# A change to a kernel

A Trainium2 kernel in raw Bass. Each change is traced through the code before it is run; then its result is given, and at the end why.

## The inputs

From the reference program:

~~~python
kernel_name = 'mk_conv_preact_d2_conv_nchw64_r2_238195'
~~~

The reference program's inputs, by name, type and shape:

~~~text
x: float32 [4, 32, 128, 128]
L0_conv_W_in: float32 [255, 32]
L0_conv_W_dw: float32 [85, 1, 3, 3]
L0_conv_fft_weight: float32 [85, 1, 1, 8, 5]
L0_conv_W_out: float32 [32, 85]
L1_conv_W_in: float32 [255, 32]
L1_conv_W_dw: float32 [85, 1, 3, 3]
L1_conv_fft_weight: float32 [85, 1, 1, 8, 5]
L1_conv_W_out: float32 [32, 85]
~~~

## The kernel

This version passes the check below.

~~~python
from contextlib import ExitStack
import numpy as np
import concourse.bass as bass
import concourse.mybir as mybir
F32 = mybir.dt.float32
F16 = mybir.dt.float16
I32 = mybir.dt.int32
ALU = mybir.AluOpType
ACT = mybir.ActivationFunctionType
AX = mybir.AxisListType
RMAX = bass.bass_isa.ReduceOp.max
LAYERS = 2
B, C, H, W = 4, 32, 128, 128
HID = 85
P = 8
TH, TW = 8, 16
PIX = TH * TW
STRIPS = H // TH
TPS = W // TW
POS = STRIPS * TPS
SC = TH * (W + 2)
SW = TH * W
GC = B * HID
NT = 3
CH = -(-GC // NT)
CHUNK0 = [min(q * CH, GC - CH) for q in range(NT)]
XS = 16.0
WS = 32.0
BS = 256.0
SS = XS * WS
UNROLL = 2 * TPS
EPS = 1e-5
MAIN, REST = 0, 1
PASSES = [(MAIN, -1), (MAIN, 0), (MAIN, 1), (MAIN, -1), (MAIN, 0), (MAIN, 1), (REST, -1), (REST, 1)]
NPASS = len(PASSES)
GROUPS = [[(0, -1, 0), (0, 0, 0), (0, 1, 0), (1, 0, 0)], [(1, -1, 0), (1, 1, 0), (1, -1, 1), (1, 1, 1)]]
def build(nc, x_in, w_in, w_dw, w_fft, w_out, basis, eye16, eye32, fold, y_out):
    ctx = ExitStack()
    with ctx:
        def sb(name, shape, dt=F32):
            return ctx.enter_context(nc.sbuf_tensor(name, shape, dt))
        def sem(name):
            return ctx.enter_context(nc.semaphore(name))
        x = sb("x", [128, H + 2, W])
        xn = sb("xn", [128, 2, TH + 2, W])
        parts = [sb(f"parts{i}", [128, 2, 3, SC], F16) for i in range(2)]
        stack = [sb(f"stack{i}", [128, 2, B, SC], F16) for i in range(2)]
        bas = sb("bas", [128, 4, 128], F16)
        id16 = sb("id16", [128, 128], F16)
        id32 = sb("id32", [128, 128])
        fold_sb = sb("fold_sb", [P * (P // 2 + 1), 128])
        win = sb("win", [128, 3 * HID])
        wdw = sb("wdw", [128, 9 * HID])
        fft = sb("fft", [P * (P // 2 + 1), HID])
        v32 = sb("v32", [128, 9, HID])
        vh = sb("vh", [128, 9, HID], F16)
        vl = sb("vl", [128, 9, HID], F16)
        wh = sb("wh", [128, 3 * HID], F16)
        wl = sb("wl", [128, 3 * HID], F16)
        amax = sb("amax", [128, 3])
        amaxr = sb("amaxr", [128, 3])
        m2 = sb("m2", [128, 2])
        p2 = sb("p2", [128, 2])
        ip2 = sb("ip2", [128, 2])
        cw = [sb(f"cw{i}", [128, NPASS, HID], F16) for i in range(LAYERS)]
        gw = [sb(f"gw{i}", [128, 2, HID], F16) for i in range(LAYERS)]
        fw = [sb(f"fw{i}", [128, 2, GC], F16) for i in range(LAYERS)]
        weff = [sb(f"weff{i}", [128, HID]) for i in range(LAYERS)]
        wo = [sb(f"wo{i}", [128, NT, 128]) for i in range(LAYERS)]
        gsc = [sb(f"gsc{i}", [128, 1]) for i in range(LAYERS)]
        osc = [sb(f"osc{i}", [128, 1]) for i in range(LAYERS)]
        st = sb("st", [128, 2 * STRIPS, 6])
        mv = sb("mv", [128, 2])
        ve = sb("ve", [128, 1])
        sd = sb("sd", [128, 1])
        nr = sb("nr", [128, 4])
        rstd = sb("rstd", [128, 1])
        xt = sb("xt", [128, 2, 256], F16)
        fh = sb("fh", [128, 2, 128], F16)
        fl = sb("fl", [128, 2, 128], F16)
        g = sb("g", [128, 2, GC])
        y32 = sb("y32", [128, 2, GC])
        yh = sb("yh", [128, 2, GC], F16)
        yl = sb("yl", [128, 2, GC], F16)
        f = sb("f", [128, 2, GC])
        ft = sb("ft", [128, 2, NT * 128])
        def bank(name):
            return ctx.enter_context(nc.psum_tensor(name, [128, 512], F32))
        ps_s = [bank("ps_s0"), bank("ps_s1")]
        ps_g, ps_xt, ps_x, ps_z, ps_ft, ps_o = (bank(n) for n in ("ps_g", "ps_xt", "ps_x", "ps_z", "ps_ft", "ps_o"))
        s_const = sem("s_const")
        s_w = [sem(f"s_w{i}") for i in range(LAYERS)]
        s_wo = sem("s_wo")
        s_x = [sem(f"s_x{i}") for i in range(STRIPS)]
        s_zero = sem("s_zero")
        s_gap = sem("s_gap")
        s_amax = sem("s_amax")
        s_all = sem("s_all")
        s_fold = sem("s_fold")
        s_chain = sem("s_chain")
        s_free = sem("s_free")
        s_cw = sem("s_cw")
        s_var = sem("s_var")
        s_sd = sem("s_sd")
        s_xn = sem("s_xn")
        s_xh = sem("s_xh")
        s_xl = sem("s_xl")
        s_stk = [sem("s_stk0"), sem("s_stk1")]
        s_xtp = sem("s_xtp")
        s_xt = sem("s_xt")
        s_fp = sem("s_fp")
        s_fh = sem("s_fh")
        s_fl = sem("s_fl")
        s_z = sem("s_z")
        s_y = sem("s_y")
        s_yh = sem("s_yh")
        s_yl = sem("s_yl")
        s_gate = sem("s_gate")
        s_gelu = sem("s_gelu")
        s_s = sem("s_s")
        s_f = sem("s_f")
        s_ftp = sem("s_ftp")
        s_ft = sem("s_ft")
        s_o = sem("s_o")
        s_res = sem("s_res")
        s_out = sem("s_out")
        block = ctx.enter_context(nc.Block())
        def need(eng, semaphore, value):
            if not isinstance(value, int) or value > 0:
                eng.wait_ge(semaphore, value)
        LEAD = 4
        FIRST = 4
        ITERS = (POS - LEAD - FIRST) // UNROLL
        TAIL = FIRST + ITERS * UNROLL
        def schedule(eng, step):
            for i in range(-LEAD, FIRST):
                step(i, 0, True)
            with eng.Fori(0, ITERS) as it:
                for i in range(FIRST, FIRST + UNROLL):
                    step(i, it, False)
            for i in range(TAIL, POS + 2):
                step(i, 0, True)
        def live(i, offset, edge):
            return not edge or 0 <= i + offset < POS
        def staged(i):
            return i // TPS + 2, i % TPS - 4
        def store(sp, s):
            sp.wait_ge(s_res, (LAYERS - 1) * POS + (s + 1) * TPS)
            sp.dma_start(y_out[:, s * SW:(s + 1) * SW], x[:, 1 + TH * s:1 + TH * s + TH, :].rearrange("p r w -> p (r w)")).then_inc(s_out, 16)
        @block.sync
        def _(sp):
            def load_weights(l):
                if l:
                    sp.wait_ge(s_free, l)
                for b in range(B):
                    sp.dma_start(win[C * b:C * b + C, :], w_in[l]).then_inc(s_w[l], 16)
                sp.dma_start(wdw[:, :], w_dw[l].partition_broadcast(128)).then_inc(s_w[l], 16)
                sp.dma_start(fft[:, :], w_fft[l]).then_inc(s_w[l], 16)
            load_weights(0)
            sp.dma_start(fold_sb[:, :], fold).then_inc(s_const, 16)
            sp.dma_start(bas[:, :, :], basis).then_inc(s_const, 16)
            sp.dma_start(id16[:, :], eye16).then_inc(s_const, 16)
            sp.dma_start(id32[:, :], eye32).then_inc(s_const, 16)
            for s in range(STRIPS):
                sp.dma_start(x[:, 1 + TH * s:1 + TH * s + TH, :].rearrange("p r w -> p (r w)"), x_in[:, s * SW:(s + 1) * SW]).then_inc(s_x[s], 16)
            sp.wait_ge(s_gap, LAYERS)
            for l in range(LAYERS):
                for b in range(B):
                    lo = b * HID
                    while lo < (b + 1) * HID:
                        q = lo // CH
                        hi = min((b + 1) * HID, (q + 1) * CH)
                        sp.dma_start(wo[l][lo - CHUNK0[q]:hi - CHUNK0[q], q, C * b:C * b + C],
                                     w_out[l][lo - b * HID:hi - b * HID, :]).then_inc(s_wo, 16)
                        lo = hi
            load_weights(1)
            for l in range(LAYERS):
                for s in range(STRIPS):
                    need(sp, s_s, l * POS + (s - 1) * TPS)
                    sp.wait_ge(s_xh, 3 * (l * STRIPS + s + 1))
                    sp.wait_ge(s_xl, 3 * (l * STRIPS + s + 1))
                    for kind in (MAIN, REST):
                        for k, (part, dy, dx) in enumerate(GROUPS[kind]):
                            for b in range(B):
                                sp.dma_start(stack[s % 2][C * k:C * k + C, kind, b, 0:SC - TH * dx],
                                             parts[s % 2][C * b:C * b + C, part, 1 + dy, TH * dx:SC])\
                                    .then_inc(s_stk[s % 2], 16)
                    if l == LAYERS - 1 and s >= 2:
                        store(sp, s - 2)
            for s in (STRIPS - 2, STRIPS - 1):
                store(sp, s)
            sp.wait_ge(s_out, 16 * STRIPS)
        @block.tensor
        def _(pe):
            mm = nc.tensor.matmul
            pe.wait_ge(s_const, 64)
            for l in range(LAYERS):
                pe.wait_ge(s_w[l], 16 * (B + 2))
                need(pe, s_free, l)
                mm(ps_z[:, 0:HID], fold_sb[:, :], fft[:, :], start=True, stop=True).then_inc(s_fold, 1)
            for l in range(LAYERS):
                pe.wait_ge(s_cw, l + 1)
                pe.wait_ge(s_wo, 16 * 12)
                base = l * POS
                def step(i, it, edge, l=l, base=base):
                    n = base + i + UNROLL * it
                    sk = stack[(i // TPS) % 2]
                    s = ps_s[i % 2]
                    def conv(b):
                        for m, (kind, dx) in enumerate(PASSES):
                            col = TH * (1 + TW * (i % TPS) + dx)
                            pix = sk[:, kind, b, col:col + PIX]
                            mm(s[:, HID * b:HID * (b + 1)], pix, cw[l][:, m, :],
                               start=(b == 0 and m == 0), stop=False)
                            if m == 1:
                                for part in range(2):
                                    gate = mm(ps_g[:, HID * b:HID * (b + 1)], pix, gw[l][:, part, :],
                                              start=(b == 0 and part == 0), stop=(b == B - 1 and part == 1))
                        if b == B - 1:
                            gate.then_inc(s_gate, 1)
                    if live(i, 0, edge):
                        if i % TPS == 0:
                            strips = l * (STRIPS // 2) + i // UNROLL + 1 + it
                            pe.wait_ge(s_stk[(i // TPS) % 2], strips * 16 * 8 * B)
                        need(pe, s_f, n - 1)
                        need(pe, s_gelu, n)
                        conv(0)
                    if live(i, 4, edge):
                        if (i + 4) % TPS == 0:
                            strips = l * STRIPS + (i + 4) // TPS + 1 + 2 * it
                            pe.wait_ge(s_xh, 3 * strips)
                            pe.wait_ge(s_xl, 3 * strips)
                        need(pe, s_xt, n + 4)
                        col = TH * (1 + TW * ((i + 4) % TPS))
                        for part in range(2):
                            t = mm(ps_xt[:, 128 * part:128 * part + 128],
                                   parts[((i + 4) // TPS) % 2][:, part, 1, col:col + PIX], id16[:, :],
                                   start=(part == 0), stop=(part == 1))
                        t.then_inc(s_xtp, 1)
                    if live(i, 0, edge):
                        conv(1)
                    if live(i, 3, edge):
                        k = (i + 3) % 2
                        need(pe, s_xt, n + 4)
                        need(pe, s_fh, n + 3)
                        need(pe, s_fl, n + 3)
                        mm(ps_x[:, 0:128], xt[:, k, 0:128], bas[:, 0, :], start=True, stop=False)
                        mm(ps_x[:, 0:128], xt[:, k, 0:128], bas[:, 1, :], start=False, stop=False)
                        mm(ps_x[:, 0:128], xt[:, k, 128:256], bas[:, 0, :], start=False, stop=True).then_inc(s_fp, 1)
                    if live(i, 0, edge):
                        conv(2)
                    if live(i, 2, edge):
                        k = i % 2
                        need(pe, s_fh, n + 3)
                        need(pe, s_fl, n + 3)
                        need(pe, s_y, n + 2)
                        mm(ps_z[:, 0:GC], fh[:, k, :], fw[l][:, 0, :], start=True, stop=False)
                        mm(ps_z[:, 0:GC], fh[:, k, :], fw[l][:, 1, :], start=False, stop=False)
                        mm(ps_z[:, 0:GC], fl[:, k, :], fw[l][:, 0, :], start=False, stop=True).then_inc(s_z, 1)
                    if live(i, 0, edge):
                        conv(3)
                        k = i % 2
                        need(pe, s_yh, n + 1)
                        mm(s[:, 0:GC], bas[:, 2, :], yh[:, k, :], start=False, stop=False)
                        mm(s[:, 0:GC], bas[:, 3, :], yh[:, k, :], start=False, stop=False)
                        need(pe, s_yl, n + 1)
                        mm(s[:, 0:GC], bas[:, 2, :], yl[:, k, :], start=False, stop=True).then_inc(s_s, 1)
                    if live(i, -1, edge):
                        k = (i - 1) % 2
                        need(pe, s_f, n)
                        need(pe, s_ft, n - 1)
                        for q in range(NT):
                            t = nc.tensor.transpose(ps_ft[0:CH, q * 128:(q + 1) * 128],
                                                    f[:, k, CHUNK0[q]:CHUNK0[q] + CH], id32[:, :])
                        t.then_inc(s_ftp, 1)
                    if live(i, -2, edge):
                        k = i % 2
                        need(pe, s_ft, n - 1)
                        need(pe, s_res, n - 2)
                        for q in range(NT):
                            o = mm(ps_o[:, 0:128], wo[l][0:CH, q, :], ft[0:CH, k, q * 128:(q + 1) * 128],
                                   start=(q == 0), stop=(q == NT - 1))
                        o.then_inc(s_o, 1)
                schedule(pe, step)
        @block.scalar
        def _(act):
            for l in range(LAYERS):
                base = l * POS
                act.wait_ge(s_var, l + 1)
                nc.scalar.activation(sd[:, :], ve[:, :], ACT.Sqrt).then_inc(s_sd, 1)
                if l == 0:
                    act.wait_ge(s_zero, 6)
                def hi_part(s, it, dy, l=l):
                    act.wait_ge(s_xn, l * STRIPS + s + 2 * it + 1)
                    if dy == -1:
                        need(act, s_stk[s % 2], (l * (STRIPS // 2) + s // 2 + it) * 16 * 8 * B)
                        need(act, s_xtp, l * POS + (s - 1 + 2 * it) * TPS)
                    nc.scalar.activation(
                        parts[s % 2][:, 0, 1 + dy, TH:TH + SW].rearrange("p (w r) -> p w r", r=TH),
                        xn[:, s % 2, 1 + dy:1 + dy + TH, :].rearrange("p r w -> p w r"),
                        ACT.Copy).then_inc(s_xh, 1)
                for dy in (-1, 0, 1):
                    hi_part(0, 0, dy)
                def step(i, it, edge, l=l, base=base):
                    n = base + i + UNROLL * it
                    if live(i, 4, edge):
                        need(act, s_xtp, n + 5)
                        need(act, s_fp, n + 3)
                        nc.scalar.activation(xt[:, i % 2, :], ps_xt[:, 0:256], ACT.Copy).then_inc(s_xt, 1)
                    if live(i, 3, edge):
                        need(act, s_fp, n + 4)
                        need(act, s_z, n + 2)
                        nc.scalar.activation(fh[:, (i + 3) % 2, :], ps_x[:, 0:128], ACT.Copy,
                                             scale=1.0 / BS).then_inc(s_fh, 1)
                    if live(i, 2, edge):
                        need(act, s_y, n + 3)
                        need(act, s_s, n + 1)
                        nc.scalar.activation(yh[:, i % 2, :], y32[:, i % 2, :], ACT.Copy).then_inc(s_yh, 1)
                    if live(i, 0, edge):
                        need(act, s_gate, n + 1)
                        need(act, s_f, n - 1)
                        nc.scalar.activation(g[:, i % 2, :], ps_g[:, 0:GC], ACT.Gelu,
                                             scale=gsc[l][:, 0:1]).then_inc(s_gelu, 1)
                    if live(i, -1, edge):
                        need(act, s_ftp, n)
                        need(act, s_o, n - 2)
                        nc.scalar.activation(ft[0:CH, (i - 1) % 2, :], ps_ft[0:CH, 0:NT * 128],
                                             ACT.Copy).then_inc(s_ft, 1)
                    s, k = staged(i)
                    if 0 <= k < 3 and (not edge or s < STRIPS):
                        hi_part(s, it, k - 1)
                act.wait_ge(s_cw, l + 1)
                schedule(act, step)
        @block.gpsimd
        def _(pool):
            for l in range(LAYERS):
                nc.gpsimd.memset(wo[l][:, :, :], 0.0).then_inc(s_gap, 1)
            for l in range(LAYERS):
                pool.wait_ge(s_amax, l + 1)
                nc.gpsimd.partition_all_reduce(amaxr[:, :], amax[:, :], 128, RMAX).then_inc(s_all, 1)
        @block.vector
        def _(dve):
            links = [0]
            v = nc.vector
            def link(ins):
                links[0] += 1
                ins.then_inc(s_chain, 1)
                dve.wait_ge(s_chain, links[0])
            for i in range(2):
                v.memset(parts[i][:, :, :, 0:TH], 0.0).then_inc(s_zero, 1)
                v.memset(parts[i][:, :, :, SC - TH:SC], 0.0).then_inc(s_zero, 1)
                v.memset(stack[i][:, REST, :, SC - TH:SC], 0.0).then_inc(s_zero, 1)
            v.memset(x[:, 0, :], 0.0)
            v.memset(x[:, H + 1, :], 0.0)
            def prepare(l):
                v.memset(cw[l][:, :, :], 0.0)
                v.memset(gw[l][:, :, :], 0.0)
                v.memset(fw[l][:, :, :], 0.0)
                link(v.memset(amax[:, :], 0.0))
                dve.wait_ge(s_w[l], 16 * (B + 2))
                v.tensor_reduce(amax[:, 0:1], win[:, :], AX.X, ALU.max, apply_absolute_value=True)
                v.tensor_reduce(amax[:, 1:2], wdw[:, :], AX.X, ALU.max, apply_absolute_value=True)
                v.tensor_reduce(amax[0:40, 2:3], fft[:, :], AX.X, ALU.max,
                                apply_absolute_value=True).then_inc(s_amax, 1)
                dve.wait_ge(s_all, l + 1)
                v.tensor_scalar(m2[:, 0:1], amaxr[:, 0:1], 1e-30, None, ALU.max)
                link(v.scalar_tensor_tensor(m2[:, 1:2], amaxr[:, 1:2], 1e-30, amaxr[:, 2:3], ALU.max, ALU.max))
                link(v.tensor_scalar(p2[:, :].bitcast(I32), m2[:, :].bitcast(I32), 0x7F800000, None,
                                     ALU.bitwise_and))
                link(v.reciprocal(ip2[:, :], p2[:, :]))
                v.tensor_scalar(gsc[l][:, :], p2[:, 0:1], 1.0 / SS, None, ALU.mult)
                v.tensor_scalar(osc[l][:, :], p2[:, 0:1], p2[:, 1:2], 1.0 / SS, ALU.mult, ALU.mult)
                v.tensor_scalar(win[:, :], win[:, :], ip2[:, 0:1], WS, ALU.mult, ALU.mult)
                link(v.tensor_scalar(wdw[:, :], wdw[:, :], ip2[:, 1:2], None, ALU.mult))
                dve.wait_ge(s_fold, l + 1)
                v.tensor_scalar(weff[l][:, :], ps_z[:, 0:HID], ip2[:, 1:2], 1.0 / BS, ALU.mult, ALU.mult)
                v.tensor_copy(wh[:, :], win[:, :])
                link(v.tensor_tensor(v32[:, :, :], wdw[:, :].rearrange("p (t o) -> p t o", t=9),
                                     win[:, None, 0:HID].broadcast_to([128, 9, HID]), ALU.mult))
                v.tensor_tensor(wl[:, :], win[:, :], wh[:, :], ALU.subtract)
                link(v.tensor_copy(vh[:, :, :], v32[:, :, :]))
                link(v.tensor_tensor(vl[:, :, :], v32[:, :, :], vh[:, :, :], ALU.subtract))
                for m, (kind, dx) in enumerate(PASSES):
                    for k, (part, dy, gx) in enumerate(GROUPS[kind]):
                        if abs(dx + gx) > 1:
                            continue
                        rows = slice(C * k, C * k + C)
                        v.tensor_copy(cw[l][rows, m, :], (vl if 3 <= m < 6 else vh)[rows, 3 * (dy + 1) + dx + gx + 1, :])
                for part, src in enumerate((wh, wl)):
                    for group in (1, 3):
                        rows = slice(C * group, C * group + C)
                        v.tensor_copy(gw[l][rows, part, :], src[rows, 2 * HID:3 * HID])
                    for b in range(B):
                        rows = slice(C * b, C * b + C)
                        last = v.tensor_copy(fw[l][rows, part, HID * b:HID * b + HID], src[rows, HID:2 * HID])
                link(last)
                v.memset(m2[:, :], 0.0).then_inc(s_cw, 1)
            def strip_stats(s):
                for h in range(2):
                    row = 1 + TH * s + TH // 2 * h
                    last = v.bn_stats(st[:, 2 * s + h, :], x[:, row:row + TH // 2, :].rearrange("p r w -> p (r w)"))
                return last
            prepare(0)
            v.memset(ve[:, :], 0.0).then_inc(s_free, 1)
            for s in range(STRIPS):
                dve.wait_ge(s_x[s], 16)
                last = strip_stats(s)
            link(last)
            for l in range(LAYERS):
                base = l * POS
                link(v.bn_aggr(mv[:, :], st[:, :, :].rearrange("p a b -> p (a b)")))
                link(v.tensor_scalar(ve[:, :], mv[:, 1:2], EPS, None, ALU.add))
                v.memset(nr[:, 3:4], 0.0).then_inc(s_var, 1)
                dve.wait_ge(s_sd, l + 1)
                link(v.reciprocal(nr[:, 0:1], sd[:, :]))
                link(v.tensor_scalar(nr[:, 1:2], nr[:, 0:1], nr[:, 0:1], ve[:, 0:1], ALU.mult, ALU.mult))
                link(v.tensor_scalar(nr[:, 2:3], nr[:, 1:2], -0.5, 1.5, ALU.mult, ALU.add))
                link(v.tensor_scalar(rstd[:, :], nr[:, 2:3], nr[:, 0:1], XS, ALU.mult, ALU.mult))
                for row in (0, H + 1):
                    last = v.tensor_scalar(x[:, row, :], x[:, row, :], 0.0, mv[:, 0:1], ALU.mult, ALU.add)
                link(last)
                def norm(s, it, l=l):
                    need(dve, s_xl, 3 * (l * STRIPS + s - 1 + 2 * it))
                    v.tensor_scalar(xn[:, s % 2, :, :], x[:, bass.ds(TH * s + 2 * TH * it, TH + 2), :], mv[:, 0:1],
                                    rstd[:, 0:1], ALU.subtract, ALU.mult).then_inc(s_xn, 1)
                def lo_part(s, it, dy, l=l):
                    dve.wait_ge(s_xh, 3 * (l * STRIPS + s + 2 * it) + dy + 2)
                    part = parts[s % 2][:, :, 1 + dy, TH:TH + SW].rearrange("p a (w r) -> p a w r", r=TH)
                    v.tensor_tensor(part[:, 1], xn[:, s % 2, 1 + dy:1 + dy + TH, :].rearrange("p r w -> p w r"),
                                    part[:, 0], ALU.subtract).then_inc(s_xl, 1)
                norm(0, 0)
                for dy in (-1, 0, 1):
                    lo_part(0, 0, dy)
                if l == 0:
                    prepare(1)
                    v.memset(nr[:, 3:4], 0.0).then_inc(s_free, 1)
                def step(i, it, edge, l=l, base=base):
                    n = base + i + UNROLL * it
                    if live(i, -1, edge):
                        k = (i - 1) % 2
                        need(dve, s_s, n)
                        need(dve, s_gelu, n)
                        need(dve, s_ftp, n - 2)
                        v.tensor_tensor(f[:, k, :], ps_s[k][:, 0:GC], g[:, k, :], ALU.mult).then_inc(s_f, 1)
                    if live(i, 3, edge):
                        k = (i + 3) % 2
                        need(dve, s_fh, n + 4)
                        need(dve, s_z, n + 2)
                        v.scalar_tensor_tensor(fl[:, k, :], ps_x[:, 0:128], 1.0 / BS, fh[:, k, :],
                                               ALU.mult, ALU.subtract).then_inc(s_fl, 1)
                    if live(i, 2, edge):
                        k = i % 2
                        need(dve, s_z, n + 3)
                        need(dve, s_yl, n + 1)
                        v.tensor_tensor(y32[:, k, :].rearrange("p (b o) -> p b o", b=B),
                                        ps_z[:, 0:GC].rearrange("p (b o) -> p b o", b=B),
                                        weff[l][:, None, :].broadcast_to([128, B, HID]),
                                        ALU.mult).then_inc(s_y, 1)
                    if live(i, 2, edge):
                        need(dve, s_yh, n + 3)
                        v.tensor_tensor(yl[:, i % 2, :], y32[:, i % 2, :], yh[:, i % 2, :],
                                        ALU.subtract).then_inc(s_yl, 1)
                    if live(i, -2, edge):
                        q = i - 2
                        need(dve, s_o, n - 1)
                        xv = x[:, bass.ds(1 + TH * (q // TPS) + 2 * TH * it, TH),
                               TW * (q % TPS):TW * (q % TPS) + TW].rearrange("p r w -> p w r")
                        v.scalar_tensor_tensor(xv, ps_o[:, 0:128].rearrange("p (w r) -> p w r", r=TH),
                                               osc[l][:, 0:1], xv, ALU.mult, ALU.add).then_inc(s_res, 1)
                    s, k = staged(i)
                    if k >= 0 and (not edge or s < STRIPS):
                        if k == 0:
                            norm(s, it)
                        else:
                            lo_part(s, it, k - 2)
                schedule(dve, step)
                if l + 1 < LAYERS:
                    dve.wait_ge(s_res, base + POS)
                    for s in range(STRIPS):
                        last = strip_stats(s)
                    link(last)
def fourier():
    yy, xx = np.meshgrid(np.arange(P), np.arange(P), indexing="ij")
    comps, sources, seen = [], [], set()
    for kh in range(P):
        for kw in range(P // 2 + 1):
            if (kh, kw) in seen:
                continue
            mirror = ((-kh) % P, (-kw) % P)
            seen |= {(kh, kw), mirror}
            theta = 2 * np.pi * (kh * yy + kw * xx) / P
            src = [(kh, kw), mirror] if kw in (0, P // 2) else [(kh, kw)]
            if mirror == (kh, kw):
                comps.append(np.cos(theta) / P)
                sources.append(src[:1])
            else:
                for wave in (np.cos(theta), np.sin(theta)):
                    comps.append(wave * np.sqrt(2) / P)
                    sources.append(src)
    assert len(comps) == P * P
    return np.stack([c.reshape(-1) for c in comps], 1), sources
def constants():
    basis, sources = fourier()
    full = np.zeros((PIX, PIX))
    for pix in range(PIX):
        c, r = divmod(pix, TH)
        full[pix, (c // P) * P * P:(c // P + 1) * P * P] = basis[r * P + c % P]
    full *= BS
    packed = np.zeros((128, 4, 128), np.float16)
    for k, m in enumerate((full, full.T)):
        packed[:, 2 * k] = m.astype(np.float16)
        packed[:, 2 * k + 1] = (m - packed[:, 2 * k].astype(np.float64)).astype(np.float16)
    fold = np.zeros((P * (P // 2 + 1), 128), np.float32)
    for k, src in enumerate(sources):
        for kh, kw in src:
            fold[kh * (P // 2 + 1) + kw, [k, P * P + k]] += 1.0 / len(src)
    return {"basis": packed, "eye16": np.eye(128, dtype=np.float16), "eye32": np.eye(128, dtype=np.float32),
            "fold": fold}
def kernel(**inputs):
    import concourse.bacc as bacc
    from concourse.bass_utils import run_bass_kernel_spmd
    arrays = {"x": np.ascontiguousarray(np.asarray(inputs["x"]).reshape(B * C, H * W))}
    for l in range(LAYERS):
        raw = {k: np.asarray(inputs[f"L{l}_conv_{k}"]) for k in ("W_in", "W_dw", "fft_weight", "W_out")}
        arrays[f"w_in{l}"] = np.ascontiguousarray(raw["W_in"].T)
        arrays[f"w_dw{l}"] = np.ascontiguousarray(raw["W_dw"].reshape(HID, 9).T.reshape(9 * HID))
        arrays[f"w_fft{l}"] = np.ascontiguousarray(raw["fft_weight"].reshape(HID, -1).T)
        arrays[f"w_out{l}"] = np.ascontiguousarray(raw["W_out"].T)
    arrays.update(constants())
    nc = bacc.Bacc("TRN2", target_bir_lowering=False, num_devices=1)
    ap = {k: nc.dram_tensor("in_" + k, a.shape, mybir.dt.from_np(a.dtype), kind="ExternalInput").ap()
          for k, a in arrays.items()}
    y = nc.dram_tensor("out_y", (B * C, H * W), F32, kind="ExternalOutput").ap()
    per_layer = [[ap[f"{k}{l}"] for l in range(LAYERS)] for k in ("w_in", "w_dw", "w_fft", "w_out")]
    build(nc, ap["x"], *per_layer, ap["basis"], ap["eye16"], ap["eye32"], ap["fold"], y)
    got = run_bass_kernel_spmd(nc, [{"in_" + k: a for k, a in arrays.items()}], core_ids=[0])
    return got.results[0]["out_y"].reshape(B, C, H, W)
~~~

## The check

Each version is built for the chip and then run in the instruction-level simulator with its race detector on. The run must end, and the outputs must be finite and agree with the reference within bounds. A version can fail by a data race, a semaphore race, a deadlock, NaN or inf, wrong values, a read of memory that it has not written, or a refusal by the build. The simulator fills memory that was never written with NaN and refuses most reads of bytes that still belong to an earlier tile.

## Change 1, to the kernel above

~~~diff
--- before.py
+++ after.py
@@ -5,6 +5,7 @@
 F32 = mybir.dt.float32
 F16 = mybir.dt.float16
 I32 = mybir.dt.int32
+F32R = mybir.dt.float32r
 ALU = mybir.AluOpType
 ACT = mybir.ActivationFunctionType
 AX = mybir.AxisListType
@@ -33,6 +34,7 @@
 MAIN, REST = 0, 1
 PASSES = [(MAIN, -1), (MAIN, 0), (MAIN, 1), (MAIN, -1), (MAIN, 0), (MAIN, 1), (REST, -1), (REST, 1)]
 NPASS = len(PASSES)
+TAPS = 14
 GROUPS = [[(0, -1, 0), (0, 0, 0), (0, 1, 0), (1, 0, 0)], [(1, -1, 0), (1, 1, 0), (1, -1, 1), (1, 1, 1)]]
 def build(nc, x_in, w_in, w_dw, w_fft, w_out, basis, eye16, eye32, fold, y_out):
     ctx = ExitStack()
@@ -67,6 +69,8 @@
         fw = [sb(f"fw{i}", [128, 2, GC], F16) for i in range(LAYERS)]
         weff = [sb(f"weff{i}", [128, HID]) for i in range(LAYERS)]
         wo = [sb(f"wo{i}", [128, NT, 128]) for i in range(LAYERS)]
+        woh = [sb(f"woh{i}", [128, NT, 128], F32R) for i in range(LAYERS)]
+        wol = [sb(f"wol{i}", [128, NT, 128], F32R) for i in range(LAYERS)]
         gsc = [sb(f"gsc{i}", [128, 1]) for i in range(LAYERS)]
         osc = [sb(f"osc{i}", [128, 1]) for i in range(LAYERS)]
         st = sb("st", [128, 2 * STRIPS, 6])
@@ -83,7 +87,8 @@
         yh = sb("yh", [128, 2, GC], F16)
         yl = sb("yl", [128, 2, GC], F16)
         f = sb("f", [128, 2, GC])
-        ft = sb("ft", [128, 2, NT * 128])
+        fth = sb("fth", [128, 2, NT * 128], F32R)
+        ftl = sb("ftl", [128, 2, NT * 128], F32R)
         def bank(name):
             return ctx.enter_context(nc.psum_tensor(name, [128, 512], F32))
         ps_s = [bank("ps_s0"), bank("ps_s1")]
@@ -98,7 +103,9 @@
         s_all = sem("s_all")
         s_fold = sem("s_fold")
         s_chain = sem("s_chain")
-        s_free = sem("s_free")
+        s_v = sem("s_v")
+        s_woh = sem("s_woh")
+        s_tap = sem("s_tap")
         s_cw = sem("s_cw")
         s_var = sem("s_var")
         s_sd = sem("s_sd")
@@ -120,7 +127,9 @@
         s_s = sem("s_s")
         s_f = sem("s_f")
         s_ftp = sem("s_ftp")
-        s_ft = sem("s_ft")
+        s_fth = sem("s_fth")
+        s_ftl = sem("s_ftl")
+        s_wos = sem("s_wos")
         s_o = sem("s_o")
         s_res = sem("s_res")
         s_out = sem("s_out")
@@ -151,7 +160,7 @@
         def _(sp):
             def load_weights(l):
                 if l:
-                    sp.wait_ge(s_free, l)
+                    sp.wait_ge(s_cw, l)
                 for b in range(B):
                     sp.dma_start(win[C * b:C * b + C, :], w_in[l]).then_inc(s_w[l], 16)
                 sp.dma_start(wdw[:, :], w_dw[l].partition_broadcast(128)).then_inc(s_w[l], 16)
@@ -196,11 +205,12 @@
             pe.wait_ge(s_const, 64)
             for l in range(LAYERS):
                 pe.wait_ge(s_w[l], 16 * (B + 2))
-                need(pe, s_free, l)
+                need(pe, s_cw, l)
                 mm(ps_z[:, 0:HID], fold_sb[:, :], fft[:, :], start=True, stop=True).then_inc(s_fold, 1)
             for l in range(LAYERS):
                 pe.wait_ge(s_cw, l + 1)
-                pe.wait_ge(s_wo, 16 * 12)
+                pe.wait_ge(s_tap, TAPS * (l + 1))
+                pe.wait_ge(s_wos, 1)
                 base = l * POS
                 def step(i, it, edge, l=l, base=base):
                     n = base + i + UNROLL * it
@@ -268,18 +278,21 @@
                     if live(i, -1, edge):
                         k = (i - 1) % 2
                         need(pe, s_f, n)
-                        need(pe, s_ft, n - 1)
+                        need(pe, s_ftl, n - 1)
                         for q in range(NT):
                             t = nc.tensor.transpose(ps_ft[0:CH, q * 128:(q + 1) * 128],
                                                     f[:, k, CHUNK0[q]:CHUNK0[q] + CH], id32[:, :])
                         t.then_inc(s_ftp, 1)
                     if live(i, -2, edge):
                         k = i % 2
-                        need(pe, s_ft, n - 1)
+                        need(pe, s_ftl, n - 1)
                         need(pe, s_res, n - 2)
                         for q in range(NT):
-                            o = mm(ps_o[:, 0:128], wo[l][0:CH, q, :], ft[0:CH, k, q * 128:(q + 1) * 128],
-                                   start=(q == 0), stop=(q == NT - 1))
+                            cols = slice(q * 128, (q + 1) * 128)
+                            mm(ps_o[:, 0:128], woh[l][0:CH, q, :], fth[0:CH, k, cols], start=(q == 0), stop=False)
+                            mm(ps_o[:, 0:128], woh[l][0:CH, q, :], ftl[0:CH, k, cols], start=False, stop=False)
+                            o = mm(ps_o[:, 0:128], wol[l][0:CH, q, :], fth[0:CH, k, cols],
+                                   start=False, stop=(q == NT - 1))
                         o.then_inc(s_o, 1)
                 schedule(pe, step)
         @block.scalar
@@ -312,20 +325,20 @@
                         need(act, s_z, n + 2)
                         nc.scalar.activation(fh[:, (i + 3) % 2, :], ps_x[:, 0:128], ACT.Copy,
                                              scale=1.0 / BS).then_inc(s_fh, 1)
-                    if live(i, 2, edge):
-                        need(act, s_y, n + 3)
-                        need(act, s_s, n + 1)
-                        nc.scalar.activation(yh[:, i % 2, :], y32[:, i % 2, :], ACT.Copy).then_inc(s_yh, 1)
                     if live(i, 0, edge):
                         need(act, s_gate, n + 1)
                         need(act, s_f, n - 1)
                         nc.scalar.activation(g[:, i % 2, :], ps_g[:, 0:GC], ACT.Gelu,
                                              scale=gsc[l][:, 0:1]).then_inc(s_gelu, 1)
+                    if live(i, 2, edge):
+                        need(act, s_y, n + 3)
+                        need(act, s_s, n + 1)
+                        nc.scalar.activation(yh[:, i % 2, :], y32[:, i % 2, :], ACT.Copy).then_inc(s_yh, 1)
                     if live(i, -1, edge):
                         need(act, s_ftp, n)
                         need(act, s_o, n - 2)
-                        nc.scalar.activation(ft[0:CH, (i - 1) % 2, :], ps_ft[0:CH, 0:NT * 128],
-                                             ACT.Copy).then_inc(s_ft, 1)
+                        nc.scalar.activation(fth[0:CH, (i - 1) % 2, :], ps_ft[0:CH, 0:NT * 128],
+                                             ACT.Copy).then_inc(s_fth, 1)
                     s, k = staged(i)
                     if 0 <= k < 3 and (not edge or s < STRIPS):
                         hi_part(s, it, k - 1)
@@ -338,6 +351,39 @@
             for l in range(LAYERS):
                 pool.wait_ge(s_amax, l + 1)
                 nc.gpsimd.partition_all_reduce(amaxr[:, :], amax[:, :], 128, RMAX).then_inc(s_all, 1)
+                pool.wait_ge(s_v, l + 1)
+                for m0, part in ((0, vh), (3, vl)):
+                    for k, (_, dy, _) in enumerate(GROUPS[MAIN]):
+                        rows = slice(C * k, C * k + C)
+                        nc.gpsimd.tensor_copy(cw[l][rows, m0:m0 + 3, :],
+                                              part[rows, 3 * dy + 3:3 * dy + 6, :]).then_inc(s_tap, 1)
+                for m in (6, 7):
+                    for k, (_, dy, gx) in enumerate(GROUPS[REST]):
+                        tap = PASSES[m][1] + gx
+                        if abs(tap) > 1:
+                            continue
+                        rows = slice(C * k, C * k + C)
+                        nc.gpsimd.tensor_copy(cw[l][rows, m, :], vh[rows, 3 * dy + 3 + tap + 1, :]).then_inc(s_tap, 1)
+                pool.wait_ge(s_tap, TAPS * (l + 1))
+                if l == 0:
+                    pool.wait_ge(s_wo, 16 * 12)
+                    for i in range(LAYERS):
+                        nc.gpsimd.tensor_copy(woh[i][0:CH, :, :], wo[i][0:CH, :, :]).then_inc(s_woh, 1)
+                        pool.wait_ge(s_woh, i + 1)
+                        last = nc.gpsimd.tensor_tensor(wol[i][0:CH, :, :], wo[i][0:CH, :, :],
+                                                       woh[i][0:CH, :, :].bitcast(F32), ALU.subtract)
+                    last.then_inc(s_wos, 1)
+            for l in range(LAYERS):
+                base = l * POS
+                def step(i, it, edge, base=base):
+                    n = base + i + UNROLL * it
+                    if live(i, 2, edge):
+                        k = i % 2
+                        need(pool, s_yh, n + 3)
+                        need(pool, s_s, n + 1)
+                        nc.gpsimd.tensor_tensor(yl[:, k, :], y32[:, k, :], yh[:, k, :],
+                                                ALU.subtract).then_inc(s_yl, 1)
+                schedule(pool, step)
         @block.vector
         def _(dve):
             links = [0]
@@ -379,13 +425,7 @@
                                      win[:, None, 0:HID].broadcast_to([128, 9, HID]), ALU.mult))
                 v.tensor_tensor(wl[:, :], win[:, :], wh[:, :], ALU.subtract)
                 link(v.tensor_copy(vh[:, :, :], v32[:, :, :]))
-                link(v.tensor_tensor(vl[:, :, :], v32[:, :, :], vh[:, :, :], ALU.subtract))
-                for m, (kind, dx) in enumerate(PASSES):
-                    for k, (part, dy, gx) in enumerate(GROUPS[kind]):
-                        if abs(dx + gx) > 1:
-                            continue
-                        rows = slice(C * k, C * k + C)
-                        v.tensor_copy(cw[l][rows, m, :], (vl if 3 <= m < 6 else vh)[rows, 3 * (dy + 1) + dx + gx + 1, :])
+                v.tensor_tensor(vl[:, :, :], v32[:, :, :], vh[:, :, :], ALU.subtract).then_inc(s_v, 1)
                 for part, src in enumerate((wh, wl)):
                     for group in (1, 3):
                         rows = slice(C * group, C * group + C)
@@ -393,15 +433,14 @@
                     for b in range(B):
                         rows = slice(C * b, C * b + C)
                         last = v.tensor_copy(fw[l][rows, part, HID * b:HID * b + HID], src[rows, HID:2 * HID])
-                link(last)
-                v.memset(m2[:, :], 0.0).then_inc(s_cw, 1)
-            def strip_stats(s):
+                last.then_inc(s_cw, 1)
+            def strip_stats(s, it=0):
                 for h in range(2):
-                    row = 1 + TH * s + TH // 2 * h
-                    last = v.bn_stats(st[:, 2 * s + h, :], x[:, row:row + TH // 2, :].rearrange("p r w -> p (r w)"))
+                    row = 1 + TH * s + TH // 2 * h + 2 * TH * it
+                    last = v.bn_stats(st[:, bass.ds(2 * s + h + 4 * it, 1), :].rearrange("p a b -> p (a b)"),
+                                      x[:, bass.ds(row, TH // 2), :].rearrange("p r w -> p (r w)"))
                 return last
             prepare(0)
-            v.memset(ve[:, :], 0.0).then_inc(s_free, 1)
             for s in range(STRIPS):
                 dve.wait_ge(s_x[s], 16)
                 last = strip_stats(s)
@@ -433,15 +472,18 @@
                     lo_part(0, 0, dy)
                 if l == 0:
                     prepare(1)
-                    v.memset(nr[:, 3:4], 0.0).then_inc(s_free, 1)
                 def step(i, it, edge, l=l, base=base):
                     n = base + i + UNROLL * it
                     if live(i, -1, edge):
                         k = (i - 1) % 2
                         need(dve, s_s, n)
                         need(dve, s_gelu, n)
+                        if l + 1 < LAYERS and i % TPS == 2:
+                            need(dve, s_res, n - 2)
                         need(dve, s_ftp, n - 2)
                         v.tensor_tensor(f[:, k, :], ps_s[k][:, 0:GC], g[:, k, :], ALU.mult).then_inc(s_f, 1)
+                        if l + 1 < LAYERS and i % TPS == 2 and i > TPS:
+                            strip_stats(i // TPS - 1, it)
                     if live(i, 3, edge):
                         k = (i + 3) % 2
                         need(dve, s_fh, n + 4)
@@ -456,10 +498,12 @@
                                         ps_z[:, 0:GC].rearrange("p (b o) -> p b o", b=B),
                                         weff[l][:, None, :].broadcast_to([128, B, HID]),
                                         ALU.mult).then_inc(s_y, 1)
-                    if live(i, 2, edge):
-                        need(dve, s_yh, n + 3)
-                        v.tensor_tensor(yl[:, i % 2, :], y32[:, i % 2, :], yh[:, i % 2, :],
-                                        ALU.subtract).then_inc(s_yl, 1)
+                    if live(i, -1, edge):
+                        k = (i - 1) % 2
+                        need(dve, s_fth, n)
+                        need(dve, s_o, n - 2)
+                        v.tensor_tensor(ftl[0:CH, k, :], ps_ft[0:CH, 0:NT * 128],
+                                        fth[0:CH, k, :].bitcast(F32), ALU.subtract).then_inc(s_ftl, 1)
                     if live(i, -2, edge):
                         q = i - 2
                         need(dve, s_o, n - 1)
@@ -476,9 +520,7 @@
                 schedule(dve, step)
                 if l + 1 < LAYERS:
                     dve.wait_ge(s_res, base + POS)
-                    for s in range(STRIPS):
-                        last = strip_stats(s)
-                    link(last)
+                    link(strip_stats(STRIPS - 1))
 def fourier():
     yy, xx = np.meshgrid(np.arange(P), np.arange(P), indexing="ij")
     comps, sources, seen = [], [], set()
~~~

### Trace

1. Hunks in order.
   - `F32R` and `TAPS = 14` are added.
   - `woh`, `wol`, `fth`, `ftl` are new F32R tensors, and `ft` goes.
   - `s_free` and `s_ft` go. `s_v`, `s_woh`, `s_tap`, `s_fth`, `s_ftl`, `s_wos` come.
   - SP's `load_weights(1)` and PE's second fold wait on `s_cw`. PE's layer start waits on `s_tap` and `s_wos`.
   - The output matmul becomes three F32R matmuls per `q`, in `ps_o`.
   - ACT runs Gelu before the `yh` copy and writes `fth`.
   - Pool copies the taps into `cw`, splits `wo`, and computes `yl` in a scheduled loop.
   - DVE loses the tap copies, two memsets and the `yl` op. It gains `ftl` and layer 0 `bn_stats` inside the steps.

2. Names and space. Every printed use of `s_free`, `s_ft` and `ft` is replaced. The new tensors cost 4 × 1536 + 2 × 3072 = 12288 bytes per partition, less 3072 for `ft`. The total is about 185 KB, against roughly 208 KiB usable, so space is not close.

3. Does `TAPS` match the increments? MAIN gives 2 × 4 = 8. For m=6 the dx is -1, and gx 0 or 1 gives taps -1 and 0, so four copies. For m=7 the dx is 1, gx=1 gives 2 and is skipped, so two copies. The total is 14. The old MAIN index was `3 * (dy + 1) + dx + 1`, which for dx -1..1 is 3dy+3 to 3dy+5, exactly the new slice. REST indexes agree as well, and passes 3 to 5 still take `vl`.

4. Order around `cw`, `vh`, `vl`. DVE's `cw` memset precedes a linked memset. Pool waits `s_v >= l+1`, set by the `vl` op, which follows the linked `vh` copy. Could `prepare(1)` overwrite `vh` while Pool reads it? DVE must first pass `s_all >= 2`. Pool issues that reduce only after `pool.wait_ge(s_tap, TAPS * (l + 1))` for layer 0, so the question closes there. PE reads `cw[l]` after `s_tap` 14 or 28, which are full counts.

5. Removed `link(last)` and memsets. `s_cw` now rides on the last `fw` copy. DVE is a strict FIFO, and `gw` and `fw` are read only by PE behind `s_cw`. `wl` is covered by the link on `vh`. The next DVE work, `strip_stats` or the first step, reads none of the copied bytes. SP reloads `win`, `wdw`, `fft` after `s_cw >= 1`: their DVE readers come before it, and the fold matmul's `s_fold` was waited on by DVE. The second fold writes `ps_z` after `s_cw` 1, past the first `weff` read. Can layer 0's first z matmul hit `ps_z` before DVE reads it for `weff[1]`? It needs `s_fl` 1, issued by DVE after `prepare(1)`, so it cannot.

6. Startup cycle? Pool memsets `wo` and raises `s_gap`, and SP loads `wo`. With CH=114, batches give 1, 2, 2, 1 pieces per layer, 12 in all, matching `s_wo` 192. Pool then splits `wo` and goes to layer 1's reduce. SP's `load_weights(1)` waits `s_cw` 1, which needs only the first reduce and fold. `prepare(1)` then needs `s_w[1]`, `s_all` 2 and `s_fold` 2, all reachable. PE's wait on `s_wos` follows both folds. No cycle appears.

7. `woh` and `wol`. The copy increments `s_woh`, Pool waits i+1, then subtracts; this satisfies the Trainium skill's warning about Pool cores. Only the second `wol` op raises `s_wos`. Its completion requires all eight cores, and each core has finished its share of the first by then. Rows 0:CH are written and PE reads `[0:CH]`. Both operands of the three matmuls are F32R. High plus low restores nearly all of the fp32 value, and only the low×low product is dropped.

8. `ps_o` flags: start only on the first matmul at q=0, stop on the last at q=2, one group in its own bank.

9. `fth` and `ftl`. ACT waits `s_ftp >= n` and `s_o >= n-2`, so position i-3, the slot's last user, is consumed. DVE waits `s_fth >= n` before reading `ps_ft`, so the bank's two readers are serialized. The DVE op has one PSUM input and an SBUF output. PE rewrites `ps_ft` only after `s_ftl >= n-1`, which implies ACT's earlier read through `s_fth`. The out matmul for i-2 waits `s_ftl >= n-1`, which covers its high and low halves.

10. Pool's `yl`. For position i+2 it waits `s_yh >= n+3` and `s_s >= n+1`, so `y32` and `yh` are written and PE has read slot i. DVE rewrites `y32` after `s_yl >= n+1`, which also covers Pool's read. ACT rewrites `yh` only after `s_y`, which followed that same `s_yl`. At i=-2 in layer 0 the waits are 1 and none; at i=-2 in layer 1, n=126 and they are 129 and 127. These fit.

11. Does the new step order deadlock? In step i PE needs `s_gelu` n, `s_f` n-1, `s_y` n+2, `s_yh` and `s_yl` n+1, all from earlier steps. It finishes `s_gate` and `s_s` n+1, then its transpose needs `s_f` n, the first DVE op of step i. ACT's Gelu then `yh` need `s_gate`, `s_s` and `s_y` n+3; DVE issues that y before its `s_fth` wait. ACT then produces `fth`, and DVE continues. Pool follows `yh`. In the tail, i=129 leaves only the out matmul and residual. The graph runs forward.

12. Statistics in the loop. At i=10, `need(dve, s_res, n - 2)` is 8 at it=0, exactly positions 0 to 7, so strip 0 is final. At i=18 it is 16, strip 1. ITERS is 120 // 16 = 7, so it=6 gives strips 12 and 13, with waits 104 and 112. In the tail, i=122 gives strip 14 and waits 120. The last call handles strip 15 after `s_res` 128. The `st` index is 2s+h+4it and the row offset 16·it, both right for two strips per trip. The wait meets DVE's own increments from step i-1, already issued. `bn_aggr` follows a link, and layer 0's read of `st` was linked too. The `ds(..., 1)` view flattens to [128, 6], and 4 rows are 512 elements.

13. Forecast. No counted wait disagrees with its producer, and no new read comes before its write. The riskiest access is Pool's `yl` against DVE's reuse of `y32`, closed by `need(dve, s_yl, n + 1)` together with `need(pool, s_yh, n + 3)`. A remaining doubt is a builder rule on F32R outputs from Pool, on which the Trainium skill does not say anything. A pass is expected.

Verdict before the run: it passes the check (chance of passing: 84 in 100).

### Result

The version passed the check.

## Why change 1 passed

A near version failed with a data race:

~~~text
RaceCondition: Serialization hazard (Pool instruction with Q7 core 0 reading SBUF partitions 32-47 then Pool instruction with Q7 core 2 reading SBUF partitions 32-47): the earlier instruction is Pool instruction #22 and engine Pool is only synchronized with Pool instructions through #8 when the current instruction issues; two Q7 cores both reading, or both writing, the same 16 SBUF partitions at the same time can corrupt data and hang the Pool engine (seen on trn2 hardware). Make the Pool engine wait for the earlier instruction's completion before it issues the current one.
Earlier instruction:
[cut]
~~~

From that version to this one (the hunks that bear on the fault; 3 others are left out):

~~~diff
--- before.py
+++ after.py
@@ -35,4 +35,5 @@
 PASSES = [(MAIN, -1), (MAIN, 0), (MAIN, 1), (MAIN, -1), (MAIN, 0), (MAIN, 1), (REST, -1), (REST, 1)]
 NPASS = len(PASSES)
+TAPS = 14
 GROUPS = [[(0, -1, 0), (0, 0, 0), (0, 1, 0), (1, 0, 0)], [(1, -1, 0), (1, 1, 0), (1, -1, 1), (1, 1, 1)]]
 def build(nc, x_in, w_in, w_dw, w_fft, w_out, basis, eye16, eye32, fold, y_out):
@@ -105,4 +106,5 @@
         s_v = sem("s_v")
         s_woh = sem("s_woh")
+        s_tap = sem("s_tap")
         s_cw = sem("s_cw")
         s_var = sem("s_var")
@@ -353,5 +356,6 @@
                     for k, (_, dy, _) in enumerate(GROUPS[MAIN]):
                         rows = slice(C * k, C * k + C)
-                        nc.gpsimd.tensor_copy(cw[l][rows, m0:m0 + 3, :], part[rows, 3 * dy + 3:3 * dy + 6, :])
+                        nc.gpsimd.tensor_copy(cw[l][rows, m0:m0 + 3, :],
+                                              part[rows, 3 * dy + 3:3 * dy + 6, :]).then_inc(s_tap, 1)
                 for m in (6, 7):
                     for k, (_, dy, gx) in enumerate(GROUPS[REST]):
@@ -360,5 +364,6 @@
                             continue
                         rows = slice(C * k, C * k + C)
-                        nc.gpsimd.tensor_copy(cw[l][rows, m, :], vh[rows, 3 * dy + 3 + tap + 1, :]).then_inc(s_cw, 1)
+                        nc.gpsimd.tensor_copy(cw[l][rows, m, :], vh[rows, 3 * dy + 3 + tap + 1, :]).then_inc(s_tap, 1)
+                pool.wait_ge(s_tap, TAPS * (l + 1))
                 if l == 0:
                     pool.wait_ge(s_wo, 16 * 12)
~~~

In this code the place most easily broken is Pool's move from the tap copies to the `wo` split. The tap copies start at `C * k`. Since cores are counted from the operand's start, a copy starting at partition 32 has core 0 on 32-47. `woh[i][0:CH]` starts at 0, so core 2 serves those partitions.

The line that keeps it right is `pool.wait_ge(s_tap, TAPS * (l + 1))`, with `.then_inc(s_tap, 1)` on all 14 copies (8 MAIN, 6 REST). Pool then issues nothing at another start until every copy has completed.

The near version had no such Pool wait, and its MAIN copies raised no semaphore. Its message names core 0, then core 2, both reading 32-47, with Pool synchronized only through #8. The pair is likely a tap copy from `vh` or `vl` at start 32 and the first `woh` copy; the second instruction is cut.

The deciding rule is the message's: two Q7 cores must not both read, or both write, the same 16 partitions at once. The skill page adds that consecutive Pool instructions are no barrier.

Among themselves the tap copies are safe: each partition block always has the same start. The earlier all-reduce is ordered through `s_all`, then DVE's `s_v`. After layer 1 the wait for 28 protects `yl`. A chip run is not run.

The trace in hindsight. The forecast was right, but the trace did not reach the real risk. Step 4 quotes the deciding Pool wait, yet only to protect `vh` from `prepare(1)`. Step 7 applies the Pool-core warning only to the `woh`/`wol` pair. No step compares the start partitions of the tap copies with those of the split, and step 13 ranks `yl` as riskiest.

Step 1 is false in "two memsets": the diff removes three, on `m2`, `ve` and `nr`.

The counts 14, 12, 192, 129/127 and 104/112/120 hold on recount. The result settles step 13's doubt: the build accepted Pool's F32R outputs.

To carry over. When work moves to Pool in slices with different start partitions, check that Pool waits for their completion before its next instruction that covers those partitions from another start, even when both only read.
